# A change to a kernel

A Trainium2 kernel in raw Bass. Each change is traced through the code before it is run; then its result is given, and at the end why.

## The inputs

From the reference program:

~~~python
kernel_name = 'mk_prb_d2_jaxref_r8_22b6f9'
~~~

The reference program's inputs, by name, type and shape:

~~~text
L0_attn_x: float32 [16, 512, 128]
L0_attn_w_qkv: float32 [128, 3072]
L0_attn_w_out: float32 [1024, 128]
L0_attn_b_out: float32 [128]
L0_ffn_ln_gamma: float32 [128]
L0_ffn_ln_beta: float32 [128]
L0_ffn_fc1_q: int32 [128, 512]
L0_ffn_fc1_scales: float32 [1, 512]
L0_ffn_fc1_bias: float32 [512]
L0_ffn_fc2_q: int32 [512, 128]
L0_ffn_fc2_scales: float32 [4, 128]
L0_ffn_fc2_bias: float32 [128]
L1_attn_Wq: float32 [128, 128]
L1_attn_Wk: float32 [128, 128]
L1_attn_Wv: float32 [128, 128]
L1_attn_Wo: float32 [128, 128]
L1_attn_lambda_q1: float32 [8]
L1_attn_lambda_k1: float32 [8]
L1_attn_lambda_q2: float32 [8]
L1_attn_lambda_k2: float32 [8]
L1_attn_ln_w: float32 [16]
L1_attn_ln_b: float32 [16]
L1_ffn_ln_gamma: float32 [128]
L1_ffn_ln_beta: float32 [128]
L1_ffn_fc1_q: int32 [128, 512]
L1_ffn_fc1_scales: float32 [1, 512]
L1_ffn_fc1_bias: float32 [512]
L1_ffn_fc2_q: int32 [512, 128]
L1_ffn_fc2_scales: float32 [4, 128]
L1_ffn_fc2_bias: float32 [128]
~~~

## The kernel

This version passes the check below. Parts that the changes do not touch are left out, as marked.

~~~python
import math
from contextlib import ExitStack
import numpy as np
import concourse.bass as bass
from concourse import mybir
F32 = mybir.dt.float32
F32R = mybir.dt.float32r
BF16 = mybir.dt.bfloat16
I32 = mybir.dt.int32
ACT = mybir.ActivationFunctionType
ALU = mybir.AluOpType
AXIS = mybir.AxisListType
NB = 16
T = 512
D = 128
P = 128
NT = T // P
FF = 512
NF = FF // P
H0, DH = 16, 64
NPAIR = H0 // 2
INNER = H0 * DH
H1, DS = 8, 8
NS = 2 * H1
DV = 2 * DS
NG = 4
GS = NS // NG
LN_EPS = 1e-5
RMS_EPS = 1e-8
LAMBDA_INIT = 0.8 - 0.6 * math.exp(-0.3 * 12)
SLOPES = [2.0 ** (-0.5 * (h + 1)) for h in range(H0)]
MASKED = -3.0e38
WIDTH = [T - P * k for k in range(NT)]
OFFS = [sum(WIDTH[:k]) for k in range(NT)]
PT0 = sum(WIDTH)
ROW_KEY = 64
ROW_MAX = 96
def tables():
    half = np.arange(0, DS, 2, dtype=np.float32) / np.float32(DS)
    inv_freq = (np.float32(1.0) / np.power(np.float32(10000.0), half)).astype(np.float32)
    freqs = (np.arange(T, dtype=np.float32)[:, None] * inv_freq[None, :]).astype(np.float32)
    freqs = np.repeat(freqs, 2, axis=-1).astype(np.float64)
    sign = np.where(np.arange(DS) % 2 == 0, -1.0, 1.0)
    cos = np.cos(freqs).T
    sin = np.sin(freqs).T * sign[:, None]
    rope = np.stack([np.tile(cos, (NS, 1)), np.tile(sin, (NS, 1))], 1)
    causal = np.zeros((P, T), np.float32)
    q, k = np.arange(P)[:, None], np.arange(P)[None, :]
    causal[:, T - P:] = np.where(k > q, np.float32(MASKED), np.float32(0))
    qscale = np.zeros((P, NPAIR), np.float32)
    for p in range(NPAIR):
        for j in range(2):
            qscale[DH * j:DH * (j + 1), p] = DH ** -0.5 / SLOPES[2 * p + j]
    return {
        "t_rope": rope.astype(np.float32),
        "t_causal": causal,
        "t_causalT": np.ascontiguousarray(causal[:, T - P:].T),
        "t_qscale": qscale,
        "t_key": np.arange(T, dtype=np.float32)[None, :],
        "t_ident": np.eye(P, dtype=np.float32),
    }
NU = NS * NT
GU = GS * NT
ROWS_AT = 2
KEY_LAG = GU + 10
HEADS_AT = GU + 3
OUT_AT = GU + 8
NORM_LAG = 6
PV_AT = 1
LN_AT = NU
HT_AT = NU + 12
SPLIT_AT = NU + 5
MXB = 3
STB = 2
def l1_rows(t):
    g, r = divmod(t - ROWS_AT, GU)
    return g - 1 if r == 0 and 1 <= g <= NG else None
def l1_heads(t, at, last=NG - 1):
    g, r = divmod(t - KEY_LAG - at, GU)
    return g if r == 0 and 0 <= g < last else None
L1_STEPS = NU + KEY_LAG
ENTRY_QK = ["xnT0", "hT0", "q0", "k0"]
ENTRY_V = [f"v{n}" for n in range(2 * NT)]
ENTRY_ALL = ENTRY_QK + ENTRY_V + [f"ya{f}" for f in range(NF)] + ["fa"]
HT0_AT, QK_AT = 4, 7
V_EARLY = 3
def pj_order():
    order = []
    for s in range(NPAIR + 2):
        if 1 <= s <= NPAIR:
            order.append(f"m{s - 1}")
        if s + 1 < NPAIR:
            order += [f"q{s + 1}", f"k{s + 1}"]
        if s == NPAIR:
            order += ENTRY_QK
        if s == NPAIR + 1:
            order += ENTRY_V[:V_EARLY]
        if s >= 2 and s % 2 == 1:
            order.append(f"l{(s - 3) // 2}")
    order += ENTRY_V[V_EARLY:] + ["wo0"] + [f"ya{f}" for f in range(NF)]
    order += ["xnT1", "rq", "rqs", "rk", "rks", "vals", "fa"]
    for t in range(L1_STEPS):
        if (g := l1_rows(t)) is not None:
            order.append(f"n{g}")
        if (g := l1_heads(t, OUT_AT)) is not None:
            order.append(f"o{g}")
        if t == HT_AT:
            order.append("hT1")
    order += ["yb0", "yb1", f"o{NG - 1}", "yb2", "yb3", "oT", "fb", "wo1"]
    return order
N_PSET = 7
N_VSET = 4
N_VPREP = 19
PJ = {name: n for n, name in enumerate(pj_order())}
PJ_USES = len(PJ)
PJ_ENTRY = {name: n for n, name in enumerate(ENTRY_ALL)}
assert PJ_USES % 2 == 0
def build_program(nc, a, out):
    ctx = ExitStack()
    with ctx:
        def sb(name, shape, dt=F32):
            return ctx.enter_context(nc.sbuf_tensor(name, shape, dt))
        def ps(name):
            return ctx.enter_context(nc.psum_tensor(name, [P, T], F32))
        def sem(name):
            return ctx.enter_context(nc.semaphore(name))
        ident = sb("ident", [P, P])
        causal = sb("causal", [P, T])
        rope = sb("rope", [P, 2, T])
        qscale = sb("qscale", [P, NPAIR])
        identb = sb("identb", [P, P], BF16)
        causalb = sb("causalb", [P, P], BF16)
        ones = sb("ones", [P, 32])
        minus_half = sb("minus_half", [P, 16])
        wqkv = sb("wqkv", [P, 3 * INNER])
        wout = sb("wout", [P, NPAIR, D])
        w1 = sb("w1", [P, 2, FF])
        w2 = sb("w2", [P, 2, NF * D])
        b1 = sb("b1", [P, 2, NF])
        b1h = sb("b1h", [P, 2, NF])
        gamma = sb("gamma", [P, 2])
        beta = sb("beta", [P, 2])
        bias = sb("bias", [P, 2, D])
        w_l1 = sb("w_l1", [P, 6, D])
        lam_in = sb("lam_in", [P, 4, DS])
        lam_pr = sb("lam_pr", [P, 2, DS])
        lam_s = sb("lam_s", [P, 2])
        lam_e = sb("lam_e", [P, 2])
        lam_d = sb("lam_d", [P, 1])
        neglam = sb("neglam", [P, 1])
        lnw_in = sb("lnw_in", [P, 2, DV])
        lnw = sb("lnw", [P, 2, DV])
        x_in = sb("x_in", [P, NT, D])
        xacc = sb("xacc", [P, NT, D])
        xb = sb("xb", [P, NT, D])
        stats = sb("stats", [P, 2, NT, 6])
        mv = sb("mv", [P, 2, NT, 2])
        veps = sb("veps", [P, 2, NT])
        rstd = sb("rstd", [P, 2, NT])
        xnT = sb("xnT", [P, T])
        v0 = sb("v0", [P, NT, INNER])
        rawq = sb("rawq", [P, T])
        rawk = sb("rawk", [P, T])
        QA = sb("QA", [P, 3, 2, T], F32R)
        KA = sb("KA", [P, 3, 2, T], F32R)
        QB = sb("QB", [P, 3, 2, T], F32R)
        KB = sb("KB", [P, 3, 2, T], F32R)
        junk = sb("junk", [P, 2, T], BF16)
        mx = sb("mx", [P, 2, 16])
        mrow = sb("mrow", [16, 2, P], F32R)
        pt = sb("pt", [P, 4 * PT0])
        psums = sb("psums", [P, 4, T])
        tanh = psums[:, 0:2, :]
        xn1 = psums[:, 2, :].rearrange("p (t d) -> p t d", t=NT)
        hn1 = psums[:, 3, :].rearrange("p (t d) -> p t d", t=NT)
        xn0 = rawq[:, :].rearrange("p (t d) -> p t d", t=NT)
        hn0 = rawk[:, :].rearrange("p (t d) -> p t d", t=NT)
        hT0 = sb("hT0", [P, T])
        xnT1 = sb("xnT1", [P, T])
        hT = [hT0, xnT1]
        lsb = xnT1
        lcol = sb("lcol", [P, 16])
        rcol = sb("rcol", [P, 16])
        rbc = sb("rbc", [P, 2, T])
        big = sb("big", [P, NPAIR * T])
        keyrow = big[ROW_KEY:ROW_KEY + 1, 3 * INNER:3 * INNER + T]
        y = big[:, 0:NF * T].rearrange("p (f t) -> p f t", f=NF)
        att = big[:, :].rearrange("p (h t) -> p h t", h=NPAIR)
        rope_a, rope_b, rot, rest = (big[:, T * c:T * (c + 1)] for c in range(NF, 2 * NF))
        rbch = rbc[:, :, :].rearrange("p b t -> p (b t)").bitcast(BF16)
        parts = [[rbch[:, T * c:T * (c + 1)] for c in range(3)], [rbch[:, 3 * T:4 * T], junk[:, 0, :], junk[:, 1, :]]]
        oraw = big[:, 4 * T:6 * T].rearrange("p (b t) -> p b t", b=2)
        o1 = big[:, 6 * T:7 * T].rearrange("p (t d) -> p t d", t=NT)
        o1T = big[:, 7 * T:8 * T]
        QS = sb("QS", [P, NS, T], BF16)
        KS = sb("KS", [P, NS, T], BF16)
        nrow = sb("nrow", [16, 3, P], BF16)
        nrest = sb("nrest", [16, P])
        v1 = sb("v1", [P, NT, H1, 32])
        rinv = sb("rinv", [P, NT, GS, 1])
        onrm = sb("onrm", [P, NT, GS, DV])
        dif = sb("dif", [P, NT, 2, DV])
        sq = sb("sq", [P, NT, 2, DV])
        ms = sb("ms", [P, NT, 2, 1])
        mse = sb("mse", [P, NT, 2, 1])
        rms = sb("rms", [P, NT, 2, 1])
        od = sq
        ow = sb("ow", [P, NT, 2, DV])
        pj = [ps("pj0"), ps("pj1")]
        mxp = [ps(f"mx{n}") for n in range(MXB)]
        stp = [ps(f"st{n}") for n in range(STB)]
        op = ps("op")
        scr_r = nc.dram_tensor("scr_r", (NPAIR // 2, P, 16), F32).ap()
        scr_p = nc.dram_tensor("scr_p", (2, 3, DS, NS, T), BF16).ap()
        s_ld = sem("weights_loaded")
        s_pset = sem("pool_constants")
        s_vset = sem("vector_constants")
        s_vprep = sem("vector_prepared")
        s_aprep = sem("act_prepared")
        s_x = sem("x_loaded")
        s_lnv = sem("ln_vector_steps")
        s_lnp = sem("ln_pool_steps")
        s_pjf = [sem("pj0_full"), sem("pj1_full")]
        s_pje = [sem("pj0_free"), sem("pj1_free")]
        s_tanh = sem("tanh_done")
        s_y = sem("ffn_hidden_ready")
        s_res = sem("residual1_steps")
        s_rx = sem("residual0_steps")
        s_spa = sem("act_split")
        s_spv = sem("vector_split")
        s_mxf = sem("max_scores_ready")
        s_mxd = sem("row_max_done")
        s_mhi = sem("minus_max_high")
        s_mdma = [sem("max_rows_stored0"), sem("max_rows_stored1")]
        s_st = sem("key_scores_ready")
        s_exp = sem("exp_done")
        s_psum = sem("probs_added")
        s_psv = sem("probs_added_last_head")
        s_pv = sem("pv_done")
        s_pv1 = sem("pv1_tile_done")
        s_att = sem("attention_copied")
        s_ldma = sem("sums_spread")
        s_rc = sem("sums_inverted")
        s_rst = sem("inverse_stored")
        s_rb = sem("inverse_broadcast")
        s_nrm = sem("attention_normalised")
        s_nrmv = sem("last_pair_normalised")
        s_rot = sem("rope_steps")
        s_part = sem("parts_ready")
        s_pst = sem("parts_stored")
        s_stk = sem("stacks_filled")
        s_nth = sem("minus_max1_high")
        s_nt = sem("minus_max1_rest")
        s_nd = [sem("max1_rows_stored0"), sem("max1_rows_stored1")]
        s_or = sem("heads_copied")
        s_tl = sem("head_norm_steps")
        s_tlp = sem("head_norm_pool_steps")
        s_out = sem("result_stored")
        def pjn(name):
            n = len(ENTRY_ALL) + PJ[name]
            return n % 2, n // 2 + 1
        def entry(i, name):
            if i is None:
                return PJ_ENTRY[name] % 2, PJ_ENTRY[name] // 2 + 1
            b, u = pjn(name)
            return b, i * PB + u
        def before(i, l, n):
            if i is None:
                return 0
            return i * (2 * n) + n * (l + 1)
        def sequence(i):
            return 0 if i is None else i + 1
        PB = PJ_USES // 2
        HP = NPAIR // 2
        MXN = 8 * NPAIR + NS * NT
        L0N = 8 * NPAIR
        PSN = L0N - NT
        NSTK = 16 * 6
        stage = {}
        for n in range(4):
            stage[n] = (v0[:, n, 0:FF], v0[:, n, FF:2 * FF])
        b2_in = big[:, 4 * FF:4 * FF + 2 * D].rearrange("p (l d) -> p l d", l=2)
        bo_in = big[:, 4 * FF + 2 * D:4 * FF + 3 * D]
        causal_in = big[:, 3 * INNER + T:3 * INNER + T + P]
        loads = [
            (causal_in, a["t_causalT"]), (ident[:, :], a["t_ident"]), (causal[:, :], a["t_causal"]), (rope[:, :, :], a["t_rope"]),
            (qscale[:, :], a["t_qscale"]), (keyrow, a["t_key"]),
            (wqkv[:, :], a["L0_attn_w_qkv"]),
            (wout[:, :, :], a["L0_attn_w_out"].rearrange("(h p) d -> p h d", p=P)),
            (bo_in, a["L0_attn_b_out"].partition_broadcast(P)),
            (w_l1[:, 0, :], a["t_WqT"]), (w_l1[:, 1, :], a["t_WqsT"]), (w_l1[:, 2, :], a["t_WkT"]),
            (w_l1[:, 3, :], a["t_WksT"]), (w_l1[:, 4, :], a["t_WvT"]), (w_l1[:, 5, :], a["t_WoT"]),
            (lnw_in[:, 0, :], a["L1_attn_ln_w"].partition_broadcast(P)),
            (lnw_in[:, 1, :], a["L1_attn_ln_b"].partition_broadcast(P)),
        ]
        for n, v in enumerate(("q1", "k1", "q2", "k2")):
            loads.append((lam_in[:, n, :], a[f"L1_attn_lambda_{v}"].partition_broadcast(P)))
        for l in range(2):
            f = f"L{l}_ffn_"
            loads += [
                (b1[:, l, :], a[f + "fc1_bias"].rearrange("(f p) -> p f", p=P)),
                (gamma[:, l:l + 1], a[f + "ln_gamma"].rearrange("(p o) -> p o", o=1)),
                (beta[:, l:l + 1], a[f + "ln_beta"].rearrange("(p o) -> p o", o=1)),
                (b2_in[:, l, :], a[f + "fc2_bias"].partition_broadcast(P)),
                (stage[2 * l][0].bitcast(I32), a[f + "fc1_q"]),
                (stage[2 * l][1], a[f + "fc1_scales"].rearrange("g n -> (g n)").partition_broadcast(P)),
                (stage[2 * l + 1][0].rearrange("p (f d) -> p f d", f=NF).bitcast(I32),
                 a[f + "fc2_q"].rearrange("(f p) d -> p f d", p=P)),
                (stage[2 * l + 1][1], a[f + "fc2_scales"].rearrange("g n -> (g n)").partition_broadcast(P)),
            ]
        NLOAD = 16 * len(loads)
        block = ctx.enter_context(nc.Block())
        @block.sync
        def _(sp):
            x_v = a["L0_attn_x"].rearrange("b (t p) d -> b p t d", p=P)
            out_v = out.rearrange("b (t p) d -> b p t d", p=P)
            with nc.allow_non_contiguous_dma(reason="a few hundred biases and gains, once"):
                for dst, src in loads:
                    sp.dma_start(dst, src).then_inc(s_ld, 16)
            sp.dma_start(x_in[:, :, :], x_v[0]).then_inc(s_x, 16)
            b, n = entry(None, "fa")
            sp.wait_ge(s_pje[b], n)
            sp.dma_start(x_in[:, :, :], x_v[1 % NB]).then_inc(s_x, 16)
            def inverse(i, g):
                sp.wait_ge(s_rc, i * HP + g + 1)
                sp.dma_start(scr_r[g], rcol[:, :]).then_inc(s_rst, 16)
                inverse_stored = sp.to_reg(i * (16 * HP) + 16 * (g + 1))
                rbc_used = sp.to_reg(i * (NPAIR - 1) + 2 * g) if g else 0
                sp.wait_ge(s_ld, NLOAD)
                sp.wait_ge(s_rst, inverse_stored)
                v = scr_r[g].rearrange("(p j c) e -> j p (c e)", p=2, j=2)
                if g:
                    sp.wait_ge(s_nrm, rbc_used)
                for j in range(2):
                    sp.dma_start(rbc[DH * j:DH * (j + 1), :, :], v[j:j + 1].broadcast_to([DH, 2, T])).then_inc(s_rb, 16)
            with sp.Fori(0, NB) as i:
                for s in range(NPAIR + 2):
                    if 1 <= s <= NPAIR:
                        p = s - 1
                        b, u = pjn(f"m{p}")
                        sp.wait_ge(s_pje[b], i * PB + u)
                        for r in range(2):
                            row = QB[ROW_MAX + r:ROW_MAX + r + 1, p % 3, :, :]
                            sp.dma_start(row.bitcast(F32).rearrange("o j (c f) -> o (j c) f", f=P),
                                         mrow[0:8, r, :].bitcast(F32)).then_inc(s_mdma[p % 2], 16)
                    if s >= 4 and s % 2 == 0:
                        inverse(i, (s - 4) // 2)
                    if s >= 3 and s % 2 == 1:
                        b, u = pjn(f"l{(s - 3) // 2}")
                        sp.wait_ge(s_pje[b], i * PB + u)
                        sp.dma_start(lcol[:, :], lsb[0:P:32, :].rearrange("h (c e) -> h c e", e=16)).then_inc(s_ldma, 16)
                inverse(i, HP - 1)
                for w, dst in enumerate((QS, KS)):
                    for c in range(3):
                        sp.wait_ge(s_part, i * 6 + 3 * w + c + 1)
                        sp.dma_start(scr_p[w, c].rearrange("d s t -> s d t"), parts[w][c]).then_inc(s_pst, 16)
                    sp.wait_ge(s_pst, i * 96 + 48 * (w + 1))
                    row = 0
                    for c, n in ((0, 3), (1, 2), (2, 1)) if w == 0 else ((0, 3), (0, 2), (0, 1)):
                        src = scr_p[w].rearrange("c d s t -> c d (s t)")
                        src = src[c:c + 1].broadcast_to([n, DS, NS * T]) if w == 0 else src[c:c + n]
                        sp.dma_start(dst[row:row + DS * n, :, :].rearrange("r s t -> r (s t)"), src).then_inc(s_stk, 16)
                        row += DS * n
                for g in range(NG):
                    sp.wait_ge(s_nt, i * 2 * NG + 2 * g + 2)
                    for r in range(3):
                        row = QS[ROW_MAX + r:ROW_MAX + r + 1, GS * g:GS * (g + 1), :]
                        sp.dma_start(row.rearrange("o s (c f) -> o (s c) f", f=P), nrow[:, r, :]).then_inc(s_nd[g % 2], 16)
                x_after = sp.snap((i + 2) % NB)
                b, u = pjn("fa")
                x_used = sp.to_reg(i * PB + u)
                sp.wait_ge(s_ld, NLOAD)
                sp.wait_ge(s_pje[b], x_used)
                sp.dma_start(x_in[:, :, :], x_v[bass.ds(x_after, 1)].rearrange("b p t d -> p (b t) d")).then_inc(s_x, 16)
                b, u = pjn("wo1")
                sp.wait_ge(s_pje[b], i * PB + u)
                sp.dma_start(out_v[bass.ds(i, 1)].rearrange("b p t d -> p (b t) d"), xacc[:, :, :]).then_inc(s_out, 16)
                stored = sp.to_reg(i * 16 + 16)
                sp.wait_ge(s_ld, NLOAD)
                sp.wait_ge(s_out, stored)
            sp.wait_ge(s_x, 16 * NB + 32)
        @block.gpsimd
        def _(pool):
            pool.memset(ones[:, :], 1.0).then_inc(s_pset, 1)
            pool.memset(minus_half[:, :], -0.5).then_inc(s_pset, 1)
            pool.memset(v1[:, :, :, :], 0.0).then_inc(s_pset, 1)
            pool.memset(QS[:, :, :], 0.0).then_inc(s_pset, 1)
            pool.memset(KS[:, :, :], 0.0).then_inc(s_pset, 1)
            pool.wait_ge(s_pset, 5)
            pool.memset(v1[:, :, :, DV:DV + 1], 1.0).then_inc(s_pset, 1)
            pool.wait_ge(s_pset, 6)
            pool.memset(KS[ROW_MAX:ROW_MAX + 3, :, :], 1.0).then_inc(s_pset, 1)
            pool.wait_ge(s_pset, N_PSET)
            pool.wait_ge(s_vprep, N_VPREP)
            def ln_scale(i, l, part):
                n = before(i, l, 4) + 2 * part
                mv_there = before(i, l, 24) + (8 if part == 0 else 20)
                mv_there = mv_there if i is None else pool.to_reg(mv_there)
                pool.wait_ge(s_pset, N_PSET)
                pool.wait_ge(s_lnv, mv_there)
                pool.tensor_scalar(veps[:, part, :], mv[:, part, :, 1], 1.0, LN_EPS, ALU.mult, ALU.add).then_inc(s_lnp, 1)
                pool.wait_ge(s_lnp, n + 1)
                pool.tensor_tensor(rstd[:, part, :], veps[:, part, :], minus_half[:, 0:NT], ALU.pow).then_inc(s_lnp, 1)
            def residual1(i):
                pool.wait_ge(s_lnv, before(i, 1, 24) + 12)
                pool.tensor_tensor(xacc[:, :, :], xacc[:, :, :], xn1, ALU.add).then_inc(s_res, 1)
                pool.wait_ge(s_res, i * 2 + 1)
                pool.tensor_tensor(xacc[:, :, :], xacc[:, :, :], bias[:, 1:2, :].broadcast_to([P, NT, D]), ALU.add).then_inc(s_res, 1)
            def normalise(i, p):
                pool.wait_ge(s_rb, i * (32 * HP) + 32 * (p // 2 + 1))
                pool.wait_ge(s_att, i * NPAIR + p + 1)
                pool.tensor_tensor(att[:, p, :], att[:, p, :], rbc[:, p % 2, :], ALU.mult).then_inc(s_nrm, 1)
            ln_scale(None, 0, 0)
            ln_scale(None, 0, 1)
            with pool.Fori(0, NB) as i:
                for s in range(1, NPAIR + 2):
                    if s == 3:
                        ln_scale(i, 0, 0)
                    if s <= NPAIR:
                        p = s - 1
                        if p >= 2 and p % 2 == 0:
                            b, u = pjn(f"l{p // 2 - 1}")
                            pool.wait_ge(s_pjf[b], i * PB + u)
                        for j in range(2 if p < NPAIR - 1 else 1):
                            base = (2 * (p % 2) + j) * PT0
                            c = (2 * p + j) % 4
                            for k in range(NT):
                                n = 8 * p + 4 * j + k
                                tile = pt[:, base + OFFS[k]:base + OFFS[k] + WIDTH[k]]
                                tile_there = pool.to_reg(i * MXN + n + 1)
                                if k == 0:
                                    pool.wait_ge(s_pset, N_PSET)
                                pool.wait_ge(s_exp, tile_there)
                                if k == 0:
                                    pool.tensor_copy(psums[:, c, 0:P], tile[:, 0:P]).then_inc(s_psum, 1)
                                    continue
                                so_far = pt[:, base + P:base + T] if k == 1 else psums[:, c, P * k:T]
                                pool.wait_ge(s_psum, i * PSN + n)
                                pool.tensor_tensor(psums[:, c, P * k:T], so_far, tile, ALU.add).then_inc(s_psum, 1)
                                if p == NPAIR - 2 and (j, k) == (0, NT - 1):
                                    ln_scale(i, 0, 1)
                    if s >= 5 and s % 2 == 1:
                        normalise(i, s - 5)
                        normalise(i, s - 4)
                normalise(i, NPAIR - 2)
                ln_scale(i, 1, 0)
                residual1(i)
                for g in range(NG):
                    if g == 1:
                        ln_scale(i, 1, 1)
                    ms_there = pool.to_reg(i * 7 * NG + 7 * g + 4)
                    pool.wait_ge(s_pset, N_PSET)
                    pool.wait_ge(s_tl, ms_there)
                    pool.tensor_scalar(mse[:, :, :, :], ms[:, :, :, :], 1.0 / DV, RMS_EPS, ALU.mult, ALU.add).then_inc(s_tlp, 1)
                    pool.wait_ge(s_tlp, i * 2 * NG + 2 * g + 1)
                    pool.tensor_tensor(rms[:, :, :, 0].rearrange("p t h -> p (t h)"), mse[:, :, :, 0].rearrange("p t h -> p (t h)"),
                                       minus_half[:, 0:2 * NT], ALU.pow).then_inc(s_tlp, 1)
        @block.scalar
        def _(act):
            act.wait_ge(s_ld, NLOAD)
            act.wait_ge(s_vset, N_VSET)
            for n in range(6):
                act.activation(KB[ROW_KEY:ROW_KEY + 1, n // 2, n % 2, :], keyrow, ACT.Copy).then_inc(s_aprep, 1)
            act.activation(b1h[:, :, :], b1[:, :, :], ACT.Copy, scale=0.5).then_inc(s_aprep, 1)
            act.wait_ge(s_vprep, 2)
            act.activation(lam_e[:, :], lam_s[:, :], ACT.Exp).then_inc(s_aprep, 1)
            act.wait_ge(s_aprep, 8)
            act.wait_ge(s_pset, N_PSET)
            def transposed(b, n, l, name):
                act.wait_ge(s_pjf[b], n)
                if name == "h":
                    act.activation(hT[l][:, :], pj[b][:, :], ACT.Identity, scale=gamma[:, l:l + 1],
                                   bias=beta[:, l:l + 1]).then_inc(s_pje[b], 1)
                else:
                    act.activation((xnT, xnT1)[l][:, :], pj[b][:, :], ACT.Copy).then_inc(s_pje[b], 1)
            def ffn_act(i, l, f):
                b, n = entry(i, f"y{'ab'[l]}{f}")
                act.wait_ge(s_pjf[b], n)
                if f >= 2:
                    act.wait_ge(s_y, before(i, l, NF) + f - 1)
                act.activation(tanh[:, f % 2, :], pj[b][:, :], ACT.Tanh, scale=0.5,
                               bias=b1h[:, l, f:f + 1]).then_inc(s_tanh, 1)
                act.activation(y[:, f, :], pj[b][:, :], ACT.Identity, bias=b1[:, l, f:f + 1]).then_inc(s_pje[b], 1)
            def values(i, lo, hi):
                for n in range(lo, hi):
                    b, m = entry(i, f"v{n}")
                    act.wait_ge(s_pjf[b], m)
                    act.activation(v0[:, n // 2, T * (n % 2):T * (n % 2 + 1)], pj[b][:, :], ACT.Copy).then_inc(s_pje[b], 1)
            def split(p, seq, q_use, k_use, st_before):
                b = p % 3
                bq, nq = q_use
                bk, nk = k_use
                if p:
                    act.wait_ge(s_spv, seq * L0N + 8 * p)
                    act.wait_ge(s_spa, seq * (4 * NPAIR) + 4 * p)
                act.wait_ge(s_pjf[bq], nq)
                act.activation(rawq[:, :], pj[bq][:, :], ACT.Copy, scale=qscale[:, p:p + 1]).then_inc(s_pje[bq], 1)
                act.wait_ge(s_pjf[bk], nk)
                act.activation(rawk[:, :], pj[bk][:, :], ACT.Copy).then_inc(s_pje[bk], 1)
                if st_before is not None:
                    act.wait_ge(s_st, st_before)
                act.wait_ge(s_pje[bq], nq)
                for j in range(2):
                    act.activation(QB[0:DH, b, j, :], rawq[DH * j:DH * (j + 1), :], ACT.Copy).then_inc(s_spa, 1)
                act.wait_ge(s_pje[bk], nk)
                for j in range(2):
                    act.activation(KA[DH * (1 - j):DH * (2 - j), b, j, :], rawk[DH * j:DH * (j + 1), :],
                                   ACT.Copy).then_inc(s_spa, 1)
            def split_in_loop(i, p):
                split(p, i, entry(i, f"q{p}"), entry(i, f"k{p}"), i * MXN + 8 * (p - 2) if p >= 3 else None)
            def entry_transposed(i, part):
                transposed(*entry(i, ("xnT0", "hT0")[part]), 0, "xh"[part])
            def entry_split(i):
                act.wait_ge(s_rx, 2 if i is None else i * 2 + 4)
                split(0, sequence(i), entry(i, "q0"), entry(i, "k0"), None if i is None else i * MXN + 8 * (NPAIR - 1))
            def copy_heads(i, g):
                act.wait_ge(s_pv1, i * NG * NT + NT * (g + 1))
                act.activation(oraw[:, g % 2, :], op[:, :], ACT.Copy).then_inc(s_or, 1)
            entry_transposed(None, 0)
            entry_transposed(None, 1)
            entry_split(None)
            values(None, 0, 2 * NT)
            for f in range(NF):
                ffn_act(None, 0, f)
            with act.Fori(0, NB) as i:
                for s in range(NPAIR + 2):
                    if 1 <= s <= NPAIR:
                        p = s - 1
                        b, u = pjn(f"m{p}")
                        act.wait_ge(s_pjf[b], i * PB + u)
                        if p:
                            act.wait_ge(s_mdma[(p - 1) % 2], i * (16 * NPAIR) + 32 * ((p - 1) // 2 + 1))
                        act.activation(mrow[0:8, 0, :], pj[b][0:8, 0:P], ACT.Copy, scale=-1.0).then_inc(s_mhi, 1)
                    if s + 1 < NPAIR:
                        split_in_loop(i, s + 1)
                    if s >= 2:
                        act.wait_ge(s_pv, i * NPAIR + s - 1)
                        act.activation(att[:, s - 2, :], op[:, :], ACT.Copy).then_inc(s_att, 1)
                    if s == NPAIR:
                        entry_transposed(i, 0)
                    if 1 <= s <= NPAIR:
                        p = s - 1
                        for j in range(2):
                            base = (2 * (p % 2) + j) * PT0
                            if p >= 2:
                                act.wait_ge(s_pv, i * NPAIR + p - 1)
                                act.wait_ge(s_psum, i * PSN + 8 * (p - 2) + 4 * (j + 1))
                            for k in range(NT):
                                n = 8 * p + 4 * j + k
                                act.wait_ge(s_st, i * MXN + n + 1)
                                c0 = P if k == NT - 1 else 0
                                act.activation(pt[:, base + OFFS[k]:base + OFFS[k] + WIDTH[k]],
                                               stp[n % STB][:, c0:c0 + WIDTH[k]], ACT.Exp,
                                               scale=SLOPES[2 * p + j]).then_inc(s_exp, 1)
                                if s == NPAIR and 4 * j + k == HT0_AT:
                                    entry_transposed(i, 1)
                                if s == NPAIR and 4 * j + k == QK_AT:
                                    entry_split(i)
                    if s == NPAIR + 1:
                        values(i, 0, V_EARLY)
                    if s >= 3 and s % 2 == 1:
                        g = (s - 3) // 2
                        b, u = pjn(f"l{g}")
                        act.wait_ge(s_pjf[b], i * PB + u)
                        if g:
                            act.wait_ge(s_ldma, i * (16 * HP) + 16 * g)
                        act.activation(lsb[:, :], pj[b][:, :], ACT.Copy).then_inc(s_pje[b], 1)
                values(i, V_EARLY, 2 * NT)
                for f in range(NF):
                    ffn_act(i, 0, f)
                act.wait_ge(s_ldma, i * (16 * HP) + 16 * HP)
                transposed(*entry(i, "xnT1"), 1, "x")
                b, u = pjn("vals")
                act.wait_ge(s_pjf[b], i * PB + u)
                act.activation(v1[:, :, :, 0:DV], pj[b][:, :].rearrange("p (t h e) -> p t h e", t=NT, h=H1),
                               ACT.Copy).then_inc(s_pje[b], 1)
                for t in range(L1_STEPS):
                    if (g := l1_rows(t)) is not None:
                        b, u = pjn(f"n{g}")
                        act.wait_ge(s_pjf[b], i * PB + u)
                        if g:
                            act.wait_ge(s_nd[(g - 1) % 2], i * 96 + 48 * ((g - 1) // 2 + 1))
                        act.activation(nrow[:, 0, :], pj[b][0:16, 0:P], ACT.Copy, scale=-1.0).then_inc(s_nth, 1)
                    if (g := l1_heads(t, HEADS_AT)) is not None:
                        copy_heads(i, g)
                    if (n := t - KEY_LAG) >= 0:
                        m, j = divmod(n, GS)
                        if m >= 2 and j == 0:
                            act.wait_ge(s_pv1, i * NG * NT + m - 1)
                        act.wait_ge(s_st, i * MXN + L0N + n + 1)
                        act.activation(pt[:, (GS * (m % 2) + j) * T:(GS * (m % 2) + j + 1) * T], stp[(L0N + n) % STB][:, :],
                                       ACT.Exp, scale=float(DS) ** -0.25).then_inc(s_exp, 1)
                    if t == HT_AT:
                        transposed(*entry(i, "hT1"), 1, "h")
                ffn_act(i, 1, 0)
                copy_heads(i, NG - 1)
                for f in range(1, NF):
                    ffn_act(i, 1, f)
                b, u = pjn("oT")
                act.wait_ge(s_pjf[b], i * PB + u)
                act.activation(o1T[:, :], pj[b][:, :], ACT.Copy).then_inc(s_pje[b], 1)
        @block.vector
        def _(dve):
            for t in (QB, KB):
                dve.memset(t[DH:P, :, :, :].bitcast(F32), 0.0).then_inc(s_vset, 1)
            dve.wait_ge(s_vset, 2)
            dve.memset(QB[ROW_KEY:ROW_KEY + 1, :, :, :].bitcast(F32), 1.0).then_inc(s_vset, 1)
            dve.memset(KB[ROW_MAX:ROW_MAX + 2, :, :, :].bitcast(F32), 1.0).then_inc(s_vset, 1)
            assert N_VSET == 4
            dve.wait_ge(s_ld, NLOAD)
            dve.tensor_tensor(lam_pr[:, :, :], lam_in[:, 0:4:2, :], lam_in[:, 1:4:2, :], ALU.mult).then_inc(s_vprep, 1)
            dve.wait_ge(s_vprep, 1)
            dve.reduce_sum(lam_s[:, :], lam_pr[:, :, :], AXIS.X).then_inc(s_vprep, 1)
            dve.wait_ge(s_aprep, 8)
            dve.tensor_tensor(lam_d[:, :], lam_e[:, 1:2], lam_e[:, 0:1], ALU.subtract).then_inc(s_vprep, 1)
            dve.wait_ge(s_vprep, 3)
            dve.tensor_scalar(neglam[:, :], lam_d[:, :], -LAMBDA_INIT, None, ALU.add).then_inc(s_vprep, 1)
            dve.tensor_scalar(lnw[:, :, :], lnw_in[:, :, :], 1.0 - LAMBDA_INIT, None, ALU.mult).then_inc(s_vprep, 1)
            n_prep = 5
            for n in range(4):
                l, second = divmod(n, 2)
                asf = big[:, FF * n:FF * (n + 1)]
                dst = (w2 if second else w1)[:, l, :]
                dve.tensor_copy(asf, stage[n][0].bitcast(I32)).then_inc(s_vprep, 1)
                dve.wait_ge(s_vprep, n_prep + 1)
                dve.scalar_tensor_tensor(out=dst, in0=asf, scalar=-128.0, in1=stage[n][1],
                                         op0=ALU.add, op1=ALU.mult).then_inc(s_vprep, 1)
                n_prep += 2
                if second:
                    dve.wait_ge(s_vprep, n_prep)
                    dve.tensor_scalar(dst, dst, 0.25, None, ALU.mult).then_inc(s_vprep, 1)
                    n_prep += 1
            dve.tensor_copy(identb[:, :], ident[:, :]).then_inc(s_vprep, 1)
            dve.tensor_copy(causalb[:, :], causal_in).then_inc(s_vprep, 1)
            n_prep += 2
            dve.tensor_scalar(bias[:, :, :], b2_in, 0.5, None, ALU.mult).then_inc(s_vprep, 1)
            n_prep += 1
            dve.wait_ge(s_vprep, n_prep)
            dve.tensor_tensor(bias[:, 0, :], bias[:, 0, :], bo_in, ALU.add).then_inc(s_vprep, 1)
            n_prep += 1
            assert n_prep == N_VPREP
            dve.wait_ge(s_vprep, n_prep)
            def ln_stats(i, l, part, inp):
                n = before(i, l, 24) + 12 * part
                for t in range(NT):
                    dve.bn_stats(stats[:, part, t, :], inp[:, t, :]).then_inc(s_lnv, 1)
                stats_there = n + 4 if i is None else dve.to_reg(n + 4)
                dve.wait_ge(s_vset, N_VSET)
                dve.wait_ge(s_lnv, stats_there)
                for t in range(NT):
                    dve.bn_aggr(mv[:, part, t, :], stats[:, part, t, :]).then_inc(s_lnv, 1)
            def ln_apply(i, l, part, inp, dst):
                n = before(i, l, 24) + 12 * part
                dve.wait_ge(s_lnv, n + 8)
                dve.wait_ge(s_lnp, before(i, l, 4) + 2 * part + 2)
                for t in range(NT):
                    dve.tensor_scalar(dst[:, t, :], inp[:, t, :], mv[:, part, t, 0:1], rstd[:, part, t:t + 1],
                                      ALU.subtract, ALU.mult).then_inc(s_lnv, 1)
                dve.wait_ge(s_lnv, n + 12)
            def layer_norm(i, l, part, inp, dst):
                ln_stats(i, l, part, inp)
                ln_apply(i, l, part, inp, dst)
# ... lines 663 to 675 left out
            def ffn_dve(i, l, f):
                b, n = entry(i, f"y{'ab'[l]}{f}")
                dve.wait_ge(s_tanh, before(i, l, NF) + f + 1)
                dve.wait_ge(s_pje[b], n)
                dve.scalar_tensor_tensor(out=y[:, f, :], in0=tanh[:, f % 2, :], scalar=1.0, in1=y[:, f, :],
                                         op0=ALU.add, op1=ALU.mult).then_inc(s_y, 1)
            def ffn_end(i, l, dst, src):
                b, n = entry(i, "f" + "ab"[l])
                dve.wait_ge(s_pjf[b], n)
                if l == 0:
                    dve.wait_ge(s_rx, 2 * sequence(i) + 2)
                else:
                    dve.wait_ge(s_res, i * 2 + 2)
                dve.tensor_tensor(dst[:, :, :], pj[b][:, :].rearrange("p (t d) -> p t d", t=NT), src[:, :, :],
                                  ALU.add).then_inc(s_pje[b], 1)
            def residual0(i):
                dve.tensor_tensor(x_in[:, :, :], x_in[:, :, :], xn0, ALU.add).then_inc(s_rx, 1)
                dve.wait_ge(s_rx, 2 * sequence(i) + 1)
                dve.tensor_tensor(x_in[:, :, :], x_in[:, :, :], bias[:, 0:1, :].broadcast_to([P, NT, D]), ALU.add).then_inc(s_rx, 1)
            def split_high(p, q_use, k_use, st_before):
                b = p % 3
                if st_before is not None:
                    dve.wait_ge(s_st, st_before)
                for t, raw, (bb, n) in ((QA, rawq, q_use), (KA, rawk, k_use)):
                    dve.wait_ge(s_pje[bb], n)
                    for j in range(2):
                        r = slice(DH * j, DH * (j + 1))
                        dve.tensor_copy(t[r, b, j, :], raw[r, :]).then_inc(s_spv, 1)
            def split_low(seq, p, n):
                b = p % 3
                which, j = divmod(n, 2)
                r = slice(DH * j, DH * (j + 1))
                o = slice(DH * (1 - j), DH * (2 - j))
                dve.wait_ge(s_spv, seq * L0N + 8 * p + n + 1)
                if which == 0:
                    dve.tensor_tensor(QA[o, b, j, :], rawq[r, :], QA[r, b, j, :].bitcast(F32), ALU.subtract).then_inc(s_spv, 1)
                else:
                    dve.tensor_tensor(KB[0:DH, b, j, :], rawk[r, :], KA[r, b, j, :].bitcast(F32), ALU.subtract).then_inc(s_spv, 1)
            def entry_split(i):
                split_high(0, entry(i, "q0"), entry(i, "k0"), None if i is None else i * MXN + 8 * (NPAIR - 1))
                for n in range(4):
                    split_low(sequence(i), 0, n)
            def inverse_sums(i, g):
                dve.wait_ge(s_ldma, i * (16 * HP) + 16 * (g + 1))
                if g:
                    dve.wait_ge(s_rst, i * (16 * HP) + 16 * g)
                dve.reciprocal(rcol[:, :], lcol[:, :]).then_inc(s_rc, 1)
# ... lines 723 to 738 left out
            def head_norm_b(i, g):
                n = i * 7 * NG + 7 * g
                dve.wait_ge(s_tlp, i * 2 * NG + 2 * g + 2)
                dve.tensor_tensor(od[:, :, :, :], dif[:, :, :, :], rms[:, :, :, :].broadcast_to([P, NT, 2, DV]),
                                  ALU.mult).then_inc(s_tl, 1)
                wide = lnw[:, :, :].rearrange("p (w a b) e -> p w a b e", a=1, b=1)
                dve.wait_ge(s_tl, n + 5)
                dve.tensor_tensor(ow[:, :, :, :], od[:, :, :, :], wide[:, 0].broadcast_to([P, NT, 2, DV]),
                                  ALU.mult).then_inc(s_tl, 1)
                dve.wait_ge(s_tl, n + 6)
                dve.tensor_tensor(o1[:, :, 2 * DV * g:2 * DV * (g + 1)].rearrange("p t (h e) -> p t h e", e=DV),
                                  ow[:, :, :, :], wide[:, 1].broadcast_to([P, NT, 2, DV]), ALU.add).then_inc(s_tl, 1)
# ... lines 751 to 758 left out
            with dve.Fori(0, NB) as i:
# ... lines 760 to 837 left out
                for t in range(L1_STEPS):
                    if t == LN_AT:
                        layer_norm(i, 1, 1, xn1, hn1)
                    if t == SPLIT_AT:
# ... lines 842 to 852 left out
                    if (g := l1_heads(t, OUT_AT)) is not None:
                        head_norm_a(i, g)
                    if (g := l1_heads(t, OUT_AT + NORM_LAG)) is not None:
                        head_norm_b(i, g)
                    if t < NU:
                        g, n = divmod(t, GU)
                        m = L0N + t
                        dve.wait_ge(s_mxf, i * MXN + m + 1)
# ... lines 861 to 875 left out
        def _(pe):
# ... lines 877 to 881 left out
            def bank(i, name):
                used.append(name)
                b, n = entry(i, name)
                if i is not None or PJ_ENTRY[name] >= 2:
                    pe.wait_ge(s_pje[b], n - 1)
                return pj[b], s_pjf[b]
            def transpose4(i, name, src):
                t, full = bank(i, name)
                for k in range(NT):
                    last = pe.transpose(t[:, P * k:P * (k + 1)], src(k), ident[:, :])
                last.then_inc(full, 1)
            def project(i, name, w, x, pieces):
                t, full = bank(i, name)
                for k in range(pieces):
                    c = T // pieces
                    last = pe.matmul(t[:, c * k:c * (k + 1)], w(k), x(k), start=True, stop=True)
                last.then_inc(full, 1)
            def ffn_first(i, l, f):
                if f == 0:
                    b, n = entry(i, f"hT{l}")
                    pe.wait_ge(s_pje[b], n)
                project(i, f"y{'ab'[l]}{f}", lambda k: w1[:, l, P * f:P * (f + 1)], lambda k: hT[l][:, :], 1)
            def ffn_second(i, l):
                pe.wait_ge(s_y, before(i, l, NF) + NF)
                t, full = bank(i, "f" + "ab"[l])
                for k in range(NT):
                    for f in range(NF):
                        last = pe.matmul(t[:, D * k:D * (k + 1)], y[:, f, P * k:P * (k + 1)], w2[:, l, D * f:D * (f + 1)],
                                         start=f == 0, stop=f == NF - 1)
                last.then_inc(full, 1)
            def project_qk(i, p):
                project(i, f"q{p}", lambda k: wqkv[:, P * p:P * (p + 1)], lambda k: xnT[:, :], 1)
                project(i, f"k{p}", lambda k: wqkv[:, INNER + P * p:INNER + P * (p + 1)], lambda k: xnT[:, :], 1)
# ... lines 915 to 944 left out
            def pv0(i, p):
                pe.wait_ge(s_exp, i * MXN + 8 * p + 8)
                if p >= 1:
                    pe.wait_ge(s_att, i * NPAIR + p)
                for k in range(NT):
                    for j in range(2):
                        base = (2 * (p % 2) + j) * PT0 + OFFS[k]
                        last = pe.matmul(op[DH * j:DH * (j + 1), P * k:T], v0[:, k, DH * (2 * p + j):DH * (2 * p + j + 1)],
                                         pt[:, base:base + WIDTH[k]], start=k == 0, stop=k == NT - 1)
                last.then_inc(s_pv, 1)
            def pv1(i, g, k):
                pe.wait_ge(s_exp, i * MXN + L0N + GS * (NT * g + k) + GS)
                if k == 0 and g >= 1:
                    pe.wait_ge(s_or, i * NG + g)
                for j in range(GS):
                    last = pe.matmul(op[32 * j:32 * (j + 1), :], v1[:, k, (GS * g + j) // 2, :],
                                     pt[:, (GS * (k % 2) + j) * T:(GS * (k % 2) + j + 1) * T], start=k == 0, stop=k == NT - 1)
                last.then_inc(s_pv1, 1)
            def entry_transposes(i, part):
                pe.wait_ge(s_lnv, before(i, 0, 24) + 12 * (part + 1))
                if part == 0:
                    transpose4(i, "xnT0", lambda k: xn0[:, k, :])
                else:
                    transpose4(i, "hT0", lambda k: hn0[:, k, :])
            def entry_qk(i):
                b, n = entry(i, "xnT0")
                pe.wait_ge(s_pje[b], n)
                project_qk(i, 0)
            def entry_values(i, lo, hi):
                for n in range(lo, hi):
                    project(i, f"v{n}", lambda k: xnT[:, P * (n // 2):P * (n // 2 + 1)],
                            lambda k: wqkv[:, 2 * INNER + T * (n % 2):2 * INNER + T * (n % 2 + 1)], 1)
# ... lines 977 to 984 left out
            with pe.Fori(0, NB) as i:
# ... lines 986 to 1041 left out
                for t in range(L1_STEPS):
                    if (g := l1_rows(t)) is not None:
                        pe.wait_ge(s_mxd, i * MXN + L0N + GU * (g + 1))
                        rows, full = bank(i, f"n{g}")
                        pe.transpose(rows[0:16, 0:P], mx[:, g % 2, 0:16], ident[:, :]).then_inc(full, 1)
                    if (g := l1_heads(t, OUT_AT)) is not None:
                        pe.wait_ge(s_or, i * NG + g + 1)
                        transpose4(i, f"o{g}", lambda k: oraw[:, g % 2, P * k:P * (k + 1)])
                    if (n := t - KEY_LAG) >= 0:
                        g, r = divmod(n, GU)
                        k, j = divmod(r, GS)
                        if r == 0:
                            pe.wait_ge(s_nd[g % 2], i * 96 + 48 * (g // 2 + 1))
                        pe.wait_ge(s_exp, i * MXN + L0N + n - STB + 1)
                        pe.matmul(stp[(L0N + n) % STB][:, :], KS[0:ROW_MAX + 3, GS * g + j, P * k:P * (k + 1)],
                                  QS[0:ROW_MAX + 3, GS * g + j, :], start=True, stop=True).then_inc(s_st, 1)
                    if t < NU:
                        sub, q = divmod(t, NT)
                        m = L0N + t
# ... lines 1061 to 1063 left out
                    if n >= GS and n % GS == PV_AT:
                        pv1(i, *divmod(n // GS - 1, NT))
                    if t == HT_AT:
                        pe.wait_ge(s_lnv, before(i, 1, 24) + 24)
                        transpose4(i, "hT1", lambda k: hn1[:, k, :])
# ... lines 1069 to 1082 left out
def kernel(**inputs):
# ... lines 1084 to 1095 left out
    for name, v in data.items():
        arrays[f"in_{name}"] = v
        a[name] = nc.dram_tensor(f"in_{name}", v.shape, mybir.dt.from_np(v.dtype), kind="ExternalInput").ap()
    out = nc.dram_tensor("out_x", (NB, T, D), F32, kind="ExternalOutput").ap()
# ... lines 1100 to 1103 left out
~~~

## The check

Each version is built for the chip and then run in the instruction-level simulator with its race detector on. The run must end, and the outputs must be finite and agree with the reference within bounds. A version can fail by a data race, a semaphore race, a deadlock, NaN or inf, wrong values, a read of memory that it has not written, or a refusal by the build. The simulator fills memory that was never written with NaN and refuses most reads of bytes that still belong to an earlier tile. The race detector takes semaphore waits and drains, with what follows from them, as order. Queue order serves between TensorE's matmuls and transposes, except in the row-tile case below; on another engine it does not order a compute instruction's write after an earlier compute instruction's read, whatever the distance. It also counts as data races, when nothing orders them, two engines on one PSUM bank and 32-partition quadrant, reads included; two matmuls from different row tiles of one tiling mode into one bank and quadrant; and two Pool instructions in which different Q7 cores both read or both write the same 16 partitions, the cores being counted from each operand's start partition. A wait on an engine's compute instruction covers its earlier compute instructions. Most reads of SBUF or PSUM bytes last written under another tensor's name are refused, padding included.

## Change 1, to the kernel above

~~~diff
--- before.py
+++ after.py
@@ -65,7 +65,7 @@
 KEY_LAG = GU + 10
 HEADS_AT = GU + 3
 OUT_AT = GU + 8
-NORM_LAG = 6
+NORM_LAG = 8
 PV_AT = 1
 LN_AT = NU
 HT_AT = NU + 12
~~~

### Trace

1. The diff has one hunk: `NORM_LAG` goes from 6 to 8. Among the printed lines it is used only in the vector loop, in `l1_heads(t, OUT_AT + NORM_LAG)`, which places `head_norm_b`. That function touches `dif`, `rms`, `lnw`, `od` (which is `sq`), `ow`, `o1`, and the semaphores `s_tl` and `s_tlp`. No shape, buffer or bank changes.

2. Constants. `NS = 16`, `NT = 4`, so `NU = 64`. `GS = 4`, so `GU = 16`. `KEY_LAG = 26`, `OUT_AT = 24`, `HT_AT = 76`, and `L1_STEPS = NU + KEY_LAG = 90`, so `t` runs from 0 to 89. `pj_order` uses `OUT_AT` but not `NORM_LAG`, so the numbering of the projection banks stays as it was.

3. Where does `head_norm_b` now fall? `l1_heads` takes `divmod(t - KEY_LAG - at, GU)` and returns g when r is 0 and `0 <= g < last`, with `last = 3`.
 - Old, at = 30: t = 56, 72, 88 for g = 0, 1, 2. All are at most 89.
 - New, at = 32: t = 58, 74, 90 for g = 0, 1, 2. The value 90 lies outside `range(L1_STEPS)`.
 - `head_norm_a`, at = 24: t = 50, 66, 82, unchanged.
 So the call `head_norm_b(i, 2)` is no longer emitted in this loop.

4. Are the first two moved calls sound? g = 0: a at 50, b at 58, next a at 66. g = 1: a at 66, b at 74, next a at 82. Each b still precedes the next a, so `dif` and `od` are used up in the same sequence. `layer_norm(i, 1, 1, ...)` at t = 64 and the work from t = 69 keep their sides relative to both b calls: 58 is before 64, 74 is after 69. Pool's part for g = 0 needs `ln_scale(i, 1, 0)` and `residual1`, neither of which depends on `head_norm_b`. Before its part for g = 1, Pool runs `ln_scale(i, 1, 1)`, whose statistics are issued at t = 64, ahead of the b call at 74. No cycle arises there.

5. Could the tail after the loop supply g = 2? Those lines are left out. In the version that passes, the loop already issues b for g = 0, 1, 2, and `7 * NG` per iteration allows seven steps per group, four from a and three from b. Pool's wait `i * 7 * NG + 7 * g + 4` confirms the four, and b's own waits `n + 5` and `n + 6` confirm the three. A second b for group 2 in the tail would exceed that budget, so the tail holds group 3 only, and the change does not edit it.

6. Count `s_tl` by hand for i = 0.
 - after a(0), b(0): 7.
 - after a(1), b(1): 14.
 - after a(2): 18. Pool's wait for g = 2 is 14 + 4 = 18, met, and Pool raises `s_tlp` to 6.
 - b(2) is absent, so 18 stays where 21 was expected.
 - a(3) can add at most four, reaching 22.
 Pool's wait for g = 3 is `s_tl >= 21 + 4 = 25`. The value never exceeds 22 at that point.

7. Can DVE get beyond it? `head_norm_b(0, 3)` opens with `dve.wait_ge(s_tlp, i * 2 * NG + 2 * g + 2)`, that is `s_tlp >= 8`. Pool raises `s_tlp` from 6 to 8 only after its wait for 25. The three missing increments would come from b(3) itself, behind this wait. DVE waits for Pool and Pool waits for DVE. Waits inside `head_norm_a` are left out; if any is phrased on 21 plus a step, DVE stops sooner, with the same outcome.

8. The other engines follow. `o1` never receives group 3, so the `oT` transpose, `wo1` and the store cannot complete; SP waits on `s_pje` for `wo1`. This occurs in the first iteration, before any result is written.

9. Might a race be reported earlier? With b(2) missing, a(3) may overwrite `ms` or `dif`. Pool's g = 2 read of `ms` used to be covered by the `s_tlp` wait in b(2), which goes with the missing call. Whether a(3) reaches a write of `ms` without a stopping wait depends on left-out lines, so this is only possible. A consumer of an unwritten `o1` slice would need a complete `s_tl` count, which never comes.

10. Weighing: the moves to 58 and 74 are harmless. The move to 90 drops a whole call, leaving `s_tl` three short, and the Pool wait for 25 against the DVE wait for `s_tlp >= 8` is a cycle on every schedule. A race on `ms` ranks below it. The forecast is a deadlock in the first iteration.

Verdict before the run: it deadlocks (chance of passing: 2 in 100).

### Result

The version deadlocked.

~~~text
DeadlockException: Deadlock detected!
simulate(): machine quiescent with 12 timeline(s) still parked — deadlock:
  Core 0: DVE waits for an instruction of its own.
  The program has branches, so an instruction said to be still to come may never run.
  Core 0: DVE is stuck at I-3272 (TensorTensor, kernel.py:730): head_norm_steps (Sem145) is 19 and must be >= 22. DVE I-3067 (Reciprocal, kernel.py:728) adds 1 on each pass of its loop, and DVE is stuck in that loop at I-3272; 24 more instructions would add to it.
  Core 0: ACT is stuck at I-1896 (RegisterAlu, just before kernel.py:481): pj1_full (Sem109) is 39 and must be >= 40. PE I-3396 (Matmult, kernel.py:897) adds 1 on each pass of its loop, and PE is stuck in that loop at I-4960; 32 more instructions would add to it.
  Core 0: PE is stuck at I-4960 (Matmult, kernel.py:897): pj1_free (Sem111) is 38 and must be >= 39. DVE I-2099 (TensorScalarPtr, kernel.py:765) adds 1 on each pass of its loop, and DVE is stuck in that loop at I-3272; 32 more instructions would add to it.
  Core 0: SP is stuck at I-5029 (FusedRegOps, just before kernel.py:377): pj0_free (Sem110) is 40
~~~

## Trying a fix

Steps 3, 6 and 7 found this: `head_norm_b(i, 2)` fell to t = 90. DVE shows `head_norm_steps` at 19, which is 18 plus one step of a(3), against 22, which is 21 plus one. The repair must emit the call after a(2) and before a(3); t = 89 does.

~~~diff
--- before.py
+++ after.py
@@ -855,4 +855,6 @@
                     if (g := l1_heads(t, OUT_AT + NORM_LAG)) is not None:
                         head_norm_b(i, g)
+                    if t == L1_STEPS - 1:
+                        head_norm_b(i, NG - 2)
                     if t < NU:
                         g, n = divmod(t, GU)
~~~

The call for group 2 returns at t = 89, the last step of the loop, with a(2) at 82 and a(3) likely in the tail. `s_tl` reaches 21 before a(3), so its wait for 22 and Pool's wait for 25 can be met. `NORM_LAG` stays 8, with b at 58 and 74. The risk is left-out vector work that relied on the old places of the first two calls, or that lies between t = 88 and 89; both seem unlikely. Chance of passing: 93 in 100.

The patched version passed the check.

The run confirms that the added call for group 2 removes the deadlock; the patched version was not run on a chip. The patch cures the fault. It gives up part of the lag for group 2, seven steps instead of eight, and with `NORM_LAG` at 7 or less it would emit b(2) twice. The try counts step 7 as having "found this"; only its hedge did, since DVE never reaches that step's wait on Pool. "Likely in the tail" rests on left-out lines.

## Why change 1 failed

A call placed by `l1_heads` exists only if its step is below `L1_STEPS`. `KEY_LAG` cancels, so the last one needs `OUT_AT + NORM_LAG + 2*GU < NU`; a lag of 6 gave 62 against 64, which protected the kernel. The rule comes from the code's own counts. A chip would hang too (not run): the Trainium skill lists an unsatisfiable semaphore wait as a cause of kernel hangs.

The trace in hindsight. Step 3 decided the case, and the deadlock was forecast rightly. Step 7 is false in its cycle: "DVE waits for Pool and Pool waits for DVE". DVE stops earlier, waiting for increments of its own. Step 10 repeats it: "the Pool wait for 25 against the DVE wait for `s_tlp >= 8` is a cycle on every schedule"; DVE never reaches that wait. Step 7's hedge, "if any is phrased on 21 plus a step, DVE stops sooner", is what happened. Steps 5 and 9 lean on left-out lines; the counts fit step 5. Step 9's possible race is not reported, and DVE stopped after one increment of group 3. The patched version has b(2) again, at t = 89, so that doubt goes.

To carry over. When a lag that places calls inside a fixed-length loop changes, compute the trip of the last call and compare it with the loop's bound. A call pushed out takes its semaphore increments with it, and later absolute waits still count them.
